# A change to a kernel

A Trainium2 kernel in raw Bass. Each change is traced through the code before it is run; then its result is given, and at the end why.

## The inputs

From the reference program:

~~~python
kernel_name = 'mk_metaformer_d2_conv_nchw96_r2_6967a9'
~~~

The reference program's inputs, by name, type and shape:

~~~text
x: float32 [4, 48, 64, 64]
L0_conv_in_w: float32 [96, 48]
L0_conv_in_b: float32 [96]
L0_conv_dw_w: float32 [96, 1, 3, 3]
L0_conv_dw_b: float32 [96]
L0_conv_x_proj_weight: float32 [4, 5, 96]
L0_conv_dt_projs_weight: float32 [4, 96, 3]
L0_conv_dt_projs_bias: float32 [4, 96]
L0_conv_A_logs: float32 [384, 1]
L0_conv_Ds: float32 [384]
L0_conv_ln_w: float32 [96]
L0_conv_ln_b: float32 [96]
L0_conv_out_w: float32 [48, 96]
L0_conv_out_b: float32 [48]
L0_ffn_W1: float32 [192, 48]
L0_ffn_b1: float32 [192]
L0_ffn_W2: float32 [48, 192]
L0_ffn_b2: float32 [48]
L1_conv_in_proj_w: float32 [192, 48]
L1_conv_conv2d_w: float32 [96, 1, 3, 3]
L1_conv_m_in_proj_w: float32 [192, 96]
L1_conv_m_conv1d_w: float32 [96, 1, 3]
L1_conv_m_conv1d_b: float32 [96]
L1_conv_m_x_proj_w: float32 [38, 96]
L1_conv_m_dt_proj_w: float32 [96, 6]
L1_conv_m_dt_proj_b: float32 [96]
L1_conv_m_A_log: float32 [96, 16]
L1_conv_m_D: float32 [96]
L1_conv_m_out_proj_w: float32 [96, 96]
L1_conv_out_proj_w: float32 [48, 96]
L1_ffn_W1: float32 [192, 48]
L1_ffn_b1: float32 [192]
L1_ffn_W2: float32 [48, 192]
L1_ffn_b2: float32 [48]
~~~

## The kernel

This version passes the check below. Parts that the changes do not touch are left out, as marked.

~~~python
from contextlib import ExitStack
import concourse.bass as bass
from concourse import mybir
F32 = mybir.dt.float32
BF16 = mybir.dt.bfloat16
F16 = mybir.dt.float16
F8 = mybir.dt.float8e5
ALU = mybir.AluOpType
ACT = mybir.ActivationFunctionType
B, C, H, W = 4, 48, 64, 64
T = H * W
DI = 96
K4 = 4
R0 = 3
NS = 16
R1 = 6
P = 128
J = DI // 32
ROWS = 8
CH = ROWS * W
NCH = T // CH
TC = 1024
# ... lines 23 to 26 left out
LOG_EXP_SET, LOG_SET, SILU_SET = "natural_log_exp_and_others", "natural_log", "silu_and_others"
SLOTS = 4
CS = 256
NCS = T // CS
LEAD = 4
def done(i):
    return i + 1 + LEAD
def freed(i, slots=2):
    return i + 1 - slots + LEAD
# ... lines 36 to 38 left out
def lead(eng, *sems):
    for sem in sems:
        eng.sem_inc(sem, LEAD)
def bcast(ap, n):
    return ap.unsqueeze(1).broadcast_to([ap.shape[0], n, ap.shape[1]])
class Mem:
    def __init__(self, nc, scope, sems):
        self.nc, self.scope, self.sems = nc, scope, sems
    def sb(self, name, shape, dtype=F32):
        return self.scope.enter_context(self.nc.sbuf_tensor(name, shape, dtype))
    def ps(self, name, shape, dtype=F32):
        return self.scope.enter_context(self.nc.psum_tensor(name, shape, dtype))
    def sem(self, name):
        handle = self.nc.alloc_semaphore(name=name)
        self.sems.append(handle)
        return handle
def weights_phase(nc, D, G, sems):
    with ExitStack() as scope:
# ... lines 57 to 62 left out
        out0 = m.sb("out0", [P, J, 2, P])
        lnw = m.sb("lnw", [P, J])
        lnb = m.sb("lnb", [P, J])
        outb = m.sb("outb", [P, 1])
        wf = [[m.sb(f"w1f{i}", [P, 4, DI]), m.sb(f"w2f{i}", [DI, 4, P]),
               m.sb(f"b1f{i}", [DI, 2]), m.sb(f"b2f{i}", [P, 1])] for i in range(2)]
# ... lines 69 to 77 stand in the diff
        cast = m.sem("w_cast")
        made = m.sem("w_made")
        split = m.sem("w_split")
        alog_exp = m.sem("w_alog_exp")
# ... lines 82 to 94 stand in the diff
        def _(sp):
            for dst, src in loads:
                sp.dma_start(dst, src).then_inc(loaded, 16)
            sp.wait_ge(filled, 2)
# ... lines 99 to 101 left out
            sp.dma_start(D["xpad"][:, C, 1:H + 1, :].rearrange("b r w -> b (r w)"), one[:]).then_inc(stored, 16)
# ... lines 103 to 108 left out
        def _(pool):
            nc.gpsimd.memset(zero[:], 0.0).then_inc(filled, 1)
            nc.gpsimd.memset(one[:], 1.0).then_inc(filled, 1)
        @block.scalar
        def _(act):
            act.preload_act_table_set(LOG_EXP_SET)
            act.wait_ge(loaded, 16 * len(loads))
            nc.scalar.activation(G["a1"][:], alog1[:], ACT.Exp).then_inc(alog_exp, 1)
        @block.tensor
        def _(pe):
            pe.wait_ge(loaded, 16 * len(loads))
# ... lines 120 to 125 stand in the diff
            nc.vector.tensor_tensor(G["conv0"][:], bcast(in0[:], 3), dw0[:], ALU.mult).then_inc(made, 1)
# ... lines 127 to 133 stand in the diff
                nc.vector.tensor_copy(G[f"w2_{i}"][:], wf[i][1][:], saturate=False).then_inc(made, 1)
                nc.vector.tensor_copy(b8[i][0][:], wf[i][2][:], saturate=False).then_inc(cast, 1)
                nc.vector.tensor_copy(b8[i][1][:], wf[i][3][:], saturate=False).then_inc(cast, 1)
            dve.wait_ge(cast, 4)
            for i in range(2):
                nc.vector.tensor_copy(G[f"b1_{i}"][:], b8[i][0][:]).then_inc(made, 1)
                nc.vector.tensor_copy(G[f"b2_{i}"][:], b8[i][1][:]).then_inc(made, 1)
# ... lines 141 to 148 left out
class Norm:
    def __init__(self, nc, m, G, tag, eps, q, sq, rs):
        self.nc, self.G, self.eps, self.q, self.sq, self.rs = nc, G, eps, q, sq, rs
        self.centred, self.squared, self.var, self.log, self.rstd = (
            m.sem(f"{tag}_{x}") for x in ("centred", "squared", "var", "log", "rstd"))
    def pe_centre(self, src, s):
        for p in range(2):
            last = self.nc.tensor.matmul(self.q[s][:, p, :], self.G["cmat"][:], src[:, p, :], start=True, stop=True)
# ... lines 157 to 160 left out
    def pe_var(self, pe, i, s):
        pe.wait_ge(self.squared, i + 1)
        for p in range(2):
            last = self.nc.tensor.matmul(self.q[s][:, 2 + p, :], self.G["omat"][:], self.sq[s][:, p, :],
# ... lines 165 to 178 left out
FFN_CHAIN = {"centre": 2.0, "square": 0.7, "var": 2.0, "rstd": 1.5, "quantise": 0.7, "hid0": 1.0, "hid16_0": 1.2,
# ... lines 180 to 182 left out
        self.nc, self.G, self.layer, self.q = nc, G, layer, q
# ... lines 184 to 189 left out
        self.x_ready, self.biased, self.hid8, self.out_mm, self.out16, self.outb, self.done = (
            m.sem(f"f{layer}_{x}") for x in ("x_ready", "biased", "hid8", "out_mm", "out16", "outb", "done"))
# ... lines 192 to 199 left out
        pe.nop(nofuse=True)
# ... lines 201 to 224 left out
        dve.nop(nofuse=True)
# ... lines 226 to 229 left out
        pe.nop(nofuse=True)
# ... lines 231 to 244 left out
def tokens(i, size=CH):
    return bass.ds(i * size, size)
def load_x(sp, tile, src, i, sem, size=CH):
    for bl in range(2):
        sp.dma_start(tile[64 * bl:64 * bl + C, :, :], src[bl::2, :, tokens(i, size)].rearrange("p c t -> c p t")).then_inc(sem, 16)
def store_x(sp, dst, tile, i, sem, size=CH):
    for bl in range(2):
        sp.dma_start(dst[bl::2, :, tokens(i, size)].rearrange("p c t -> c p t"), tile[64 * bl:64 * bl + C, :, :]).then_inc(sem, 16)
def store_xn(sp, xpad, tile, i, sem, size=CH):
# ... lines 254 to 257 left out
def load_dense(sp, tile, src, i, sem, size=CH):
    sp.dma_start(tile, src[:, :, tokens(i, size)].rearrange("b d t -> d b t")).then_inc(sem, 16)
def store_dense(sp, dst, tile, i, sem, size=CH):
    sp.dma_start(dst[:, :, tokens(i, size)].rearrange("b d t -> d b t"), tile[:]).then_inc(sem, 16)
def load_pack(sp, tile, src, i, sem, size=CH):
    sp.dma_start(tile[:], src[:, :, tokens(i, size)].rearrange("j p t -> p j t")).then_inc(sem, 16)
def store_pack(sp, dst, tile, i, sem, size=CH):
    sp.dma_start(dst[:, :, tokens(i, size)].rearrange("j p t -> p j t"), tile[:]).then_inc(sem, 16)
def load_unpacked(sp, tile, src, i, sem, size=CH):
# ... lines 267 to 269 left out
def store_unpacked(sp, dst, tile, i, sem, size=CH):
    for j in range(J):
        sp.dma_start(dst[j, :, tokens(i, size)].rearrange("(b d) t -> d b t", b=B),
                     tile[32 * j:32 * j + 32, :, :]).then_inc(sem, 16)
# ... lines 274 to 283 left out
def stages_of(chain, **stages):
    turn = sum(chain.values()) / SLOTS
    start, place = 0, {"load": (SLOTS, 0.5 * turn)}
    for name, length in chain.items():
        place[name] = (SLOTS - 1 - int(start // turn), start % turn)
        start += length
    return [(place[name][0], stage) for name, stage in sorted(stages.items(), key=lambda item: place[item[0]][1])]
def norm_phase(nc, D, G, sems):
    with ExitStack() as scope:
# ... lines 293 to 296 left out
        zeroed, ready = m.sem("n_zeroed"), m.sem("n_ready")
        loaded, stored = ([m.sem(f"n_{n}{s}") for s in range(SLOTS)] for n in ("loaded", "stored"))
        chain = {"centre": 2.0, "square": 1.0, "var": 2.0, "rstd": 1.5, "scale": 1.0, "store": 1.0}
        block = scope.enter_context(nc.Block())
        @block.gpsimd
        def _(pool):
            for s in range(SLOTS):
                nc.gpsimd.memset(x[s][:], 0.0).then_inc(zeroed, 1)
# ... lines 305 to 309 left out
            def load(sp, i, s):
                sp.wait_ge(norm.centred, freed(i, SLOTS))
                sp.nop(nofuse=True)
                load_x(sp, x[s], D["x"], i, loaded[s], CS)
            def store(sp, i, s):
                sp.wait_ge(ready, done(i))
                sp.nop(nofuse=True)
                store_xn(sp, D["xpad"], xn[s], i, stored[s], CS)
# ... lines 318 to 330 left out
        def _(act):
            act.preload_act_table_set(LOG_EXP_SET)
            in_flight(act, *stages_of(chain, square=norm.act_square, rstd=norm.act_rstd))
        @block.vector
        def _(dve):
            lead(dve, ready)
            def scale(dve, i, s):
                dve.wait_ge(stored[s], dma_done(i, s, 32, SLOTS))
                norm.dve_scale(dve, i, s, xn[s][:]).then_inc(ready, 1)
            in_flight(dve, *stages_of(chain, scale=scale))
def chunk_pairs(eng, step):
    with eng.Fori(0, NCH // 2 - 1) as pair:
        for s in range(2):
            step(2 * pair + s, s, True)
    for s in range(2):
        step(NCH - 2 + s, s, False)
def dma_done(i, s, n, slots=2):
    return (i - s) * (n // slots) + n
def over_pairs(eng, n, back, step):
    def run(i0, parts, start=None, end=None):
        for mth in parts:
            def at(d):
                c, part = divmod(mth + d, n)
                return None if c == start or c == end else (i0 + c, c % 2, part)
            step(at)
    run(0, range(back), start=-1)
    with eng.Fori(0, NCH // 2 - 1) as pair:
        run(2 * pair, range(back, 2 * n + back))
    run(NCH - 2, range(back, 2 * n + back), end=2)
def take(*stages):
    def step(at):
        for d, stage in stages:
            if at(-d) is not None:
                stage(*at(-d))
    return step
class Conv:
    def __init__(self, nc, m, tag, pairs, inner, taps, cv):
        self.nc, self.pairs, self.inner, self.taps, self.cv = nc, pairs, inner, taps, cv
        self.q, self.q1 = ([m.ps(f"{tag}_q{n}{r}", [DI, CH]) for r in range(2)] for n in ("c", "1"))
        self.low, self.acc = ([m.sb(f"{tag}_{n}{r}", [DI, CH]) for r in range(2)] for n in ("low", "acc"))
        self.inner_mm, self.low_out, self.pair_mm, self.tap, self.tapped = (
            m.sem(f"{tag}_{n}") for n in ("inner_mm", "low_out", "pair_mm", "tap", "tapped"))
# ... lines 373 to 376 left out
    def products(self, pe, s, b, u):
# ... lines 378 to 384 left out
        for tap in (1, 0, 2):
            o, i = COLUMNS[tap]
            last = self.nc.tensor.matmul(out[:, :, o], self.pairs[:, tap, :], src[:, :, i], start=(tap == 1), stop=(tap == 2))
# ... lines 388 to 396 left out
        acc, low, q = (t[:].rearrange("d (r w) -> d r w", w=W) for t in (self.acc[r], self.low[r], self.q[r]))
# ... lines 398 to 405 left out
def load_conv(sp, cv, xpad, i, sem):
    sp.dma_start(cv[0:C + 1, :, :],
                 xpad[:, :, bass.ds(i * ROWS, ROWS + 2), :].rearrange("b c r w -> c b (r w)")).then_inc(sem, 16)
    sp.dma_start(cv[64:64 + C + 1, :, 0:CH],
                 xpad[:, :, bass.ds(i * ROWS + 1, ROWS), :].rearrange("b c r w -> c b (r w)")).then_inc(sem, 16)
# ... lines 411 to 413 left out
        cv = [m.sb(f"a_cv{s}", [P, B, (ROWS + 2) * W]) for s in range(2)]
        z = [m.sb(f"a_z{s}", [DI, B, CH]) for s in range(2)]
        bc = [m.sb(f"a_bc{s}", [DI, 3, CH], BF16) for s in range(2)]
        rest = [m.sb(f"a_rest{s}", [DI, CH]) for s in range(2)]
        q = [m.ps(f"a_q{s}", [DI, CH]) for s in range(2)]
        zeroed, act_z, proj, hi, left, mid, lo = (
            m.sem(f"a_{n}") for n in ("zeroed", "act_z", "proj", "hi", "left", "mid", "lo"))
        loaded, stored = ([m.sem(f"a_{n}{s}") for s in range(2)] for n in ("loaded", "stored"))
        conv = Conv(nc, m, "a", G["conv0"], G["inner0"], G["c0_low"], cv)
        nst = 16 * (J + 2)
        block = scope.enter_context(nc.Block())
        @block.gpsimd
        def _(pool):
            for s in range(2):
                nc.gpsimd.memset(cv[s][:], 0.0).then_inc(zeroed, 1)
# ... lines 429 to 477 left out
            def split_hi(i, s, b):
                if b == B - 1:
                    act.wait_ge(proj, done(i))
                    nc.scalar.activation(bc[s][:, 0, :], q[s][:], ACT.Identity).then_inc(hi, 1)
            def split_mid(i, s, b):
                if b == B - 1:
                    act.wait_ge(left, done(i))
                    nc.scalar.activation(bc[s][:, 1, :], rest[s][:], ACT.Identity).then_inc(mid, 1)
# ... lines 486 to 493 left out
            def split_left(i, s, b):
                if b == B - 1:
                    dve.wait_ge(hi, done(i))
                    nc.vector.tensor_tensor(rest[s][:], q[s][:], bc[s][:, 0, :], ALU.subtract).then_inc(left, 1)
            def split_lo(i, s, b):
                if b == B - 1:
                    dve.wait_ge(mid, done(i))
                    nc.vector.tensor_tensor(bc[s][:, 2, :], rest[s][:], bc[s][:, 1, :], ALU.subtract).then_inc(lo, 1)
# ... lines 502 to 515 left out
        sp_l, dl, da, u, h, g = ([m.sb(f"b_{n}{s}", [P, TC]) for s in range(2)]
                                 for n in ("l", "dl", "da", "u", "h", "g"))
        q_dt = [m.ps(f"b_qdt{s}", [P, TC]) for s in range(2)]
# ... lines 519 to 530 left out
        block = scope.enter_context(nc.Block())
        def seen(tile, col, piece, parts=1, part=0):
# ... lines 533 to 566 left out
            def store(j):
                sp.wait_ge(summed, done(j))
                sp.nop(nofuse=True)
                sp.dma_start(D["y0"][bass.ds(j, 1)].rearrange("o p t -> (o p) t"), yrow[:]).then_inc(y_stored, 16)
# ... lines 571 to 696 left out
def back0_phase(nc, D, G, sems):
    with ExitStack() as scope:
# ... lines 699 to 703 left out
        zeroed, mean, centred, squared, var, log, rstd, normed, proj, x1, xn_ready = (
            m.sem(f"c_{n}") for n in ("zeroed", "mean", "centred", "squared", "var", "log", "rstd", "normed", "proj",
                                      "x1", "xn_ready"))
        loaded, stored, stored_n = ([m.sem(f"c_{n}{s}") for s in range(SLOTS)] for n in ("loaded", "stored", "stored_n"))
        ffn = Ffn(nc, m, G, 0, q, sq, rs)
        norm = Norm(nc, m, G, "c1n", EPS6, q, sq, rs)
        chain = {"y_mean": 3.0, "y_centre": 1.0, "y_square": 0.9, "y_var": 3.0, "y_rstd": 0.9, "y_norm": 1.0,
                 "proj": 5.0, "x1": 0.8, **FFN_CHAIN, "store": 0.5,
                 "n_centre": 2.0, "n_square": 0.7, "n_var": 2.0, "n_rstd": 1.5, "n_scale": 0.7, "n_store": 0.5}
        block = scope.enter_context(nc.Block())
        @block.gpsimd
        def _(pool):
            for s in range(SLOTS):
                nc.gpsimd.memset(xin[s][:], 0.0).then_inc(zeroed, 1)
# ... lines 718 to 723 left out
            def load(sp, i, s):
                sp.wait_ge(x1, freed(i, SLOTS))
                sp.nop(nofuse=True)
                load_x(sp, xin[s], D["x"], i, loaded[s], CS)
                load_pack(sp, y[s], D["y0"], i, loaded[s], CS)
            def store(sp, i, s):
                sp.wait_ge(ffn.done, done(i))
                sp.nop(nofuse=True)
                store_x(sp, D["x2"], x[s], i, stored[s], CS)
# ... lines 733 to 760 left out
                        last = nc.tensor.matmul(q[s][:, 2 + p, :], G["out0"][:, j, p, :], y[s][:, j, :],
                                                start=(j == 0), stop=(j == J - 1))
# ... lines 763 to 788 left out
        def _(dve):
# ... lines 790 to 801 left out
            def add(dve, i, s):
# ... lines 803 to 806 left out
            in_flight(dve, *stages_of(chain, y_centre=y_centre, y_norm=y_norm, x1=add_x, quantise=ffn.dve_quantise,
                                      hid8=ffn.dve_hidden, add=add, n_scale=n_scale))
def front1_phase(nc, D, G, sems):
    with ExitStack() as scope:
        m = Mem(nc, scope, sems)
        cv = [m.sb(f"d_cv{s}", [P, B, (ROWS + 2) * W]) for s in range(2)]
# ... lines 813 to 831 stand in the diff
            for s in range(2):
                sp.sem_inc(stored[s], nst)
                load_conv(sp, cv[s], D["xpad"], s, loaded[s])
            def step(i, s, more):
                last = B * i + B - 1
                if more:
                    sp.wait_ge(gate_mm, done(last))
                    sp.nop(nofuse=True)
                    load_conv(sp, cv[s], D["xpad"], i + 2, loaded[s])
                for ready, name, tile, store in ((gate, "gate1", gt, store_dense), (z_ready, "sz1", sz, store_unpacked),
                                                 (xm_ready, "xm1", xm, store_unpacked)):
# ... lines 843 to 848 stand in the diff
                sp.nop(nofuse=True)
# ... lines 850 to 876 stand in the diff
                conv.copy_low(act, b, B * i + b)
            def gate_of(i, s, b):
                if b == 0:
                    act.wait_ge(stored[s], dma_done(i, s, nst))
                act.wait_ge(gate_mm, done(B * i + b))
                nc.scalar.activation(gt[s][:, b, :], q_g[:], ACT.Silu).then_inc(gate, 1)
            def u_of(i, s, b):
                u = B * i + b
                act.wait_ge(u_mm, done(u))
                act.wait_ge(tapped1, freed(u))
                nc.scalar.activation(u1[s][:, b, 2:2 + CH], q_u[:], ACT.Identity).then_inc(u_out, 1)
            def xa_of(i, s, b):
                u = B * i + b
                act.wait_ge(conv.tapped, done(u))
                act.wait_ge(z_mm, freed(u))
# ... lines 892 to 904 stand in the diff
            def taps1(i, s, b):
                u, r = B * i + b, b % 2
                dve.wait_ge(u_out, freed(u, B))
                nc.vector.tensor_copy(u1[s][:, b, 0:2], u1[1 - s][:, b, CH:CH + 2]).then_inc(tail, 1)
                dve.wait_ge(u_out, done(u))
                dve.wait_ge(tail, done(u))
                dve.wait_ge(xm_ready, freed(u))
                nc.vector.tensor_scalar(acc1[r][:], u1[s][:, b, 0:CH], G["l1_c1w"][:, 0:1], None, ALU.mult).then_inc(tap1, 1)
                for tap in (1, 2):
# ... lines 914 to 1037 stand in the diff
        dl, du, xm, sz, y = ([m.sb(f"s_{n}{s}", [P, J, CH]) for s in range(2)] for n in ("dl", "du", "xm", "sz", "y"))
        bc = [m.sb(f"s_bc{s}", [DI, 4, CH], BF16) for s in range(2)]
        bs = [m.sb(f"s_bs{r}", [P, CH]) for r in range(2)]
        ub, h, g = ([m.sb(f"s_{n}{r}", [P, J, CH]) for r in range(2)] for n in ("ub", "h", "g"))
# ... lines 1042 to 1046 left out
        (cleared, d_made, b_mm, b_out, c_mm, da, ub_ready, scanned, kept, read, added, y_ready) = (
            m.sem(f"s_{n}") for n in ("cleared", "d_made", "b_mm", "b_out", "c_mm", "da", "ub_ready", "scanned", "kept",
                                      "read", "added", "y_ready"))
        loaded, stored = ([m.sem(f"s_{n}{s}") for s in range(2)] for n in ("loaded", "stored"))
        nld = 16 * (3 + 4)
        block = scope.enter_context(nc.Block())
        @block.sync
        def _(sp):
            def load(i, s):
                for part in range(3):
                    sp.dma_start(bc[s][32 * part:32 * part + 32, :, :],
                                 D["bc1"][part, :, tokens(i)].rearrange("(g r) t -> r g t", g=4)).then_inc(loaded[s], 16)
                for tile, name in ((dl, "delta1"), (du, "du1"), (xm, "xm1"), (sz, "sz1")):
                    load_pack(sp, tile[s], D[name], i, loaded[s])
# ... lines 1061 to 1063 left out
            def step(i, s, more):
                sp.wait_ge(y_ready, done(i))
                sp.nop(nofuse=True)
                if more:
                    load(i + 2, s)
                store_pack(sp, D["ym1"], y[s], i, stored[s])
# ... lines 1070 to 1107 left out
            def step(at):
                for d, part in ((-2, c_of), (1, b_of), (-3, add_up)):
                    if at(d) is not None:
                        part(*at(d))
# ... lines 1112 to 1136 left out
            def step(at):
                for d, part in ((1, b_out_of), (0, decay), (-1, keep)):
                    if at(d) is not None:
                        part(*at(d))
# ... lines 1141 to 1197 left out
def back1_phase(nc, D, G, sems):
    with ExitStack() as scope:
        m = Mem(nc, scope, sems)
        xin, x, sq, rs = ([m.sb(f"g_{n}{s}", [P, 2, CS]) for s in range(SLOTS)] for n in ("xin", "x", "sq", "rs"))
        y, gt = ([m.sb(f"g_{n}{s}", [DI, B, CS]) for s in range(SLOTS)] for n in ("y", "gt"))
        q = [m.ps(f"g_q{s}", [P, 4, CS]) for s in range(SLOTS)]
        zeroed, inner, gated, proj, x3 = (m.sem(f"g_{n}") for n in ("zeroed", "inner", "gated", "proj", "x3"))
        loaded, stored = ([m.sem(f"g_{n}{s}") for s in range(SLOTS)] for n in ("loaded", "stored"))
        ffn = Ffn(nc, m, G, 1, q, sq, rs)
        chain = {"inner": 3.5, "gate": 1.2, "proj": 3.5, "x3": 0.8, **FFN_CHAIN, "store": 0.5}
        block = scope.enter_context(nc.Block())
        @block.gpsimd
        def _(pool):
            for s in range(SLOTS):
                nc.gpsimd.memset(xin[s][:], 0.0).then_inc(zeroed, 1)
# ... lines 1213 to 1217 left out
            def load(sp, i, s):
                sp.wait_ge(x3, freed(i, SLOTS))
                sp.nop(nofuse=True)
                load_x(sp, xin[s], D["x2"], i, loaded[s], CS)
                load_unpacked(sp, y[s], D["ym1"], i, loaded[s], CS)
                load_dense(sp, gt[s][:], D["gate1"], i, loaded[s], CS)
            def store(sp, i, s):
                sp.wait_ge(ffn.done, done(i))
                sp.nop(nofuse=True)
                store_x(sp, D["out"], x[s], i, stored[s], CS)
# ... lines 1228 to 1232 left out
        def _(pe):
# ... lines 1234 to 1238 left out
                    last = nc.tensor.matmul(q[s][0:DI, b, :], G["l1_mout"][:], y[s][:, b, :], start=True, stop=True)
                last.then_inc(inner, 1)
            def project(pe, i, s):
                pe.wait_ge(gated, done(i))
                for p in range(2):
                    for bl in range(2):
                        last = nc.tensor.matmul(q[s][:, p, :], G["l1_out"][:, bl, :], y[s][:, 2 * p + bl, :],
# ... lines 1246 to 1253 left out
        def _(act):
            act.preload_act_table_set(LOG_EXP_SET)
            in_flight(act, *stages_of(chain, square=ffn.norm.act_square, rstd=ffn.norm.act_rstd,
                                      hid16_0=ffn.act_hidden0, hid16_1=ffn.act_hidden1, out16=ffn.act_out))
        @block.vector
        def _(dve):
            lead(dve, gated, x3, ffn.done)
            def gate(dve, i, s):
                dve.wait_ge(inner, done(i))
                nc.vector.tensor_tensor(y[s][:], q[s][0:DI, :, :], gt[s][:], ALU.mult).then_inc(gated, 1)
            def add_x(dve, i, s):
                dve.wait_ge(proj, done(i))
                dve.wait_ge(stored[s], dma_done(i, s, 32, SLOTS))
                nc.vector.tensor_tensor(x[s][:], q[s][:, 0:2, :], xin[s][:], ALU.add).then_inc(x3, 1)
            def add(dve, i, s):
                ffn.dve_out(dve, i, s, x[s][:])
            in_flight(dve, *stages_of(chain, gate=gate, x3=add_x, quantise=ffn.dve_quantise, hid8=ffn.dve_hidden, add=add))
KEPT = [("cmat", [P, P], F32), ("omat", [P, P], F32), ("o96", [P, P], F32), ("ident", [P, P], F32),
        ("selbc0", [DI, 2 * K4, P], BF16), ("seln", [DI, 8, P], BF16), ("eps", [P, 3], F32),
        ("conv0", [CIN, 3, DI], F32), ("conv1", [CIN, 3, DI], F32), ("inner0", [C + 1, DI], F32),
        ("inner1", [C + 1, DI], F32), ("c0_low", [DI, 3], F32), ("c1_low", [DI, 3], F32), ("l1_min_x", [DI, DI], F32),
# ... lines 1275 to 1282 stand in the diff
           ("bc0", [3, 32, T], BF16), ("dtw0", [3, B * R0 + 1, J * K4 * P], BF16), ("y0", [J, P, T], F32), ("x2", [B, C, T], F32), ("gate1", [B, DI, T], F32),
           ("xm1", [J, P, T], F32), ("sz1", [J, P, T], F32), ("bc1", [3, P, T], BF16), ("delta1", [J, P, T], F32),
           ("du1", [J, P, T], F32), ("ym1", [J, P, T], F32)]
def build(nc, D):
    for name, shape, dtype in SCRATCH:
# ... lines 1288 to 1294 stand in the diff
            with nc.Block() as block:
                @block.gpsimd
                def _(pool):
                    for sem in sems:
                        pool.sem_clear(sem)
            for sem in sems:
                nc.release_semaphore(sem)
def kernel(**inputs):
# ... lines 1303 to 1313 left out
    put = {"x": a["x"].reshape(B, C, T)}
# ... lines 1315 to 1320 left out
    put["eps"] = np.tile(np.array([[1e-5, 1e-6, 1.0]], f32), (P, 1))
# ... lines 1322 to 1354 left out
    dtw, dtb = a["L0_conv_dt_projs_weight"], a["L0_conv_dt_projs_bias"]
    l0_dt = np.zeros((B * R0 + 1, J, K4, B, 32), f32)
# ... lines 1357 to 1372 left out
    l0_out = np.zeros((B, 32, J, 2, 2, 64), f32)
# ... lines 1374 to 1382 left out
    for i in range(2):
# ... lines 1384 to 1393 left out
        put[f"f{i}_b2"] = x_column(a[f"L{i}_ffn_b2"])
    put["l1_alog"] = np.moveaxis(per_channel(a["L1_conv_m_A_log"].T), 0, 1)
    put["l1_min_x"] = a["L1_conv_m_in_proj_w"][:DI].T
    put["l1_min_z"] = a["L1_conv_m_in_proj_w"][DI:].T
# ... lines 1398 to 1416 stand in the diff
    for bl in range(2):
        l1_out[:, bl, bl, :C] = a["L1_conv_out_proj_w"].T
    put["l1_out"] = l1_out.reshape(DI, 2, P)
    nc = bacc.Bacc("TRN2", target_bir_lowering=False, num_devices=1)
    D, arrays = {}, {}
    for name, v in put.items():
        v = np.ascontiguousarray(v)
        arrays[f"in_{name}"] = v
        D[name] = nc.dram_tensor(f"in_{name}", list(v.shape), mybir.dt.from_np(v.dtype), kind="ExternalInput").ap()
    D["out"] = nc.dram_tensor("out_x", [B, C, T], F32, kind="ExternalOutput").ap()
# ... lines 1427 to 1429 left out
~~~

## The check

Each version is built for the chip and then run in the instruction-level simulator with its race detector on. The run must end, and the outputs must be finite and agree with the reference within bounds. A version can fail by a data race, a semaphore race, a deadlock, NaN or inf, wrong values, a read of memory that it has not written, or a refusal by the build. The simulator fills memory that was never written with NaN and refuses most reads of bytes that still belong to an earlier tile.

## Change 1, to the kernel above

~~~diff
--- before.py
+++ after.py
@@ -69,9 +69,11 @@
         b8 = [[m.sb(f"b1e{i}", [DI, 2], F8), m.sb(f"b2e{i}", [P, 1], F8)] for i in range(2)]
         dtw = m.sb("dtw", [B * R0 + 1, J * K4 * P])
         dt_parts = [m.sb(f"dt_part{i}", [B * R0 + 1, J * K4 * P], BF16) for i in range(3)]
+        dt1 = [m.sb(f"dt1_{n}", [R1, DI]) for n in ("in", "out")]
         zero = m.sb("zero", [P, 1024])
         one = m.sb("one", [B, T])
         ps = m.ps("ps_bias", [P, 1])
+        ps_dt = m.ps("ps_dt", [DI, DI])
         loaded = m.sem("w_loaded")
         filled = m.sem("w_filled")
         bias_mm = m.sem("w_bias_mm")
@@ -82,13 +84,13 @@
         stored = m.sem("w_stored")
         loads = [(in0[:], D["c0_in"]), (dw0[:], D["c0_dw"]), (in1[:], D["c1_in"]), (dw1[:], D["c1_dw"]),
                  (alog1[:], D["l1_alog"]),
-                 (out0[:], D["l0_out"]), (lnw[:], D["l0_lnw"]), (lnb[:], D["l0_lnb"]), (outb[:], D["l0_outb"]), (dtw[:], D["l0_dt"])]
+                 (out0[:], D["l0_out"]), (lnw[:], D["l0_lnw"]), (lnb[:], D["l0_lnb"]), (outb[:], D["l0_outb"]), (dtw[:], D["l0_dt"]), (dt1[0][:], D["l1_xdt"]), (dt1[1][:], D["l1_dtw"])]
         for i in range(2):
             loads += [(wf[i][0][:], D[f"f{i}_w1"]), (wf[i][1][:], D[f"f{i}_w2"]),
                       (wf[i][2][:], D[f"f{i}_b1"]), (wf[i][3][:], D[f"f{i}_b2"])]
         loads += [(G[k][:], D[k]) for k in ("cmat", "omat", "o96", "ident", "eps", "selbc0", "seln",
                                             "l0_dwb", "l0_xproj", "l1_gate", "l1_c1b", "l1_min_z", "l1_xbc",
-                                            "l1_xdt", "l1_dtw", "l1_D", "l1_mout", "l1_out", "l1_min_x", "l1_c1w", "c0_low", "c1_low")]
+                                            "l1_dtb", "l1_D", "l1_mout", "l1_out", "l1_min_x", "l1_c1w", "c0_low", "c1_low")]
         loads += [(G[f"inner{i}"][:], D[f"c{i}_in"][0:C + 1]) for i in range(2)]
         block = scope.enter_context(nc.Block())
         @block.sync
@@ -120,6 +122,7 @@
             for j in range(J):
                 last = nc.tensor.matmul(ps[:], out0[:, j, 0, :], lnb[:, j:j + 1], start=(j == 0), stop=(j == J - 1))
             last.then_inc(bias_mm, 1)
+            nc.tensor.matmul(ps_dt[:], dt1[0][:], dt1[1][:], start=True, stop=True).then_inc(bias_mm, 1)
         @block.vector
         def _(dve):
             dve.wait_ge(loaded, 16 * len(loads))
@@ -127,7 +130,8 @@
             nc.vector.tensor_tensor(G["conv1"][:], bcast(in1[:], 3), dw1[:], ALU.mult).then_inc(made, 1)
             for j in range(J):
                 nc.vector.tensor_scalar(G["out0"][:, j], out0[:, j], lnw[:, j:j + 1], None, ALU.mult).then_inc(made, 1)
-            dve.wait_ge(bias_mm, 1)
+            dve.wait_ge(bias_mm, 2)
+            nc.vector.tensor_copy(G["l1_dt"][:], ps_dt[:]).then_inc(made, 1)
             nc.vector.tensor_tensor(G["out0_bias"][:], ps[:], outb[:], ALU.add).then_inc(made, 1)
             for i in range(2):
                 nc.vector.tensor_copy(G[f"w1_{i}"][:], wf[i][0][:], saturate=False).then_inc(made, 1)
@@ -813,19 +817,38 @@
         xa, acc1 = ([m.sb(f"d_{n}{r}", [DI, CH]) for r in range(2)] for n in ("xa", "acc1"))
         u1 = [m.sb(f"d_u{s}", [DI, B, 2 + CH]) for s in range(2)]
         gt, xm, sz = ([m.sb(f"d_{n}{s}", [DI, B, CH]) for s in range(2)] for n in ("gt", "xm", "sz"))
-        q_g, q_u, q_z = (m.ps(f"d_q{n}", [DI, CH]) for n in ("g", "u", "z"))
+        ab, relu = ([m.sb(f"d_{n}{s}", [DI, B, CH]) for s in range(2)] for n in ("ab", "relu"))
+        e, w = (m.sb(f"d_{n}", [DI, B, CH]) for n in ("e", "w"))
+        bc = [m.sb(f"d_bc{s}", [P, 3, CH], BF16) for s in range(2)]
+        rest = m.sb("d_rest", [P, CH])
+        q_g, q_u, q_dt = (m.ps(f"d_q{n}", [DI, CH]) for n in ("g", "u", "dt"))
+        q_bc = m.ps("d_qbc", [P, CH])
         zeroed, xa_ready, gate_mm, gate, u_mm, u_out, tail, tap1, tapped1, xm_ready, z_mm, z_ready = (
             m.sem(f"d_{n}") for n in ("zeroed", "xa_ready", "gate_mm", "gate", "u_mm", "u_out", "tail", "tap1", "tapped1",
                                       "xm_ready", "z_mm", "z_ready"))
+        dt_mm, absd, clipped = (m.sem(f"d_{n}") for n in ("dt_mm", "absd", "clipped"))
+        bc_mm, hi, left, mid, lo, expd, one_e, lnd, lost, fixed, delta, driven = (
+            m.sem(f"d_{n}") for n in ("bc_mm", "hi", "left", "mid", "lo", "expd", "one_e", "lnd", "lost", "fixed",
+                                      "delta", "driven"))
         loaded, stored = ([m.sem(f"d_{n}{s}") for s in range(2)] for n in ("loaded", "stored"))
         conv = Conv(nc, m, "d", G["conv1"], G["inner1"], G["c1_low"], cv)
-        nst = 16 * (1 + 2 * J)
+        nst = 16 * (1 + 4 * J + 1)
         block = scope.enter_context(nc.Block())
         @block.gpsimd
         def _(pool):
             for s in range(2):
                 nc.gpsimd.memset(cv[s][:], 0.0).then_inc(zeroed, 1)
             nc.gpsimd.memset(u1[1][:], 0.0).then_inc(zeroed, 1)
+            lead(pool, fixed, driven)
+            def fix(i, s, b):
+                if b == B - 1:
+                    pool.wait_ge(lost, done(i))
+                    nc.gpsimd.tensor_tensor(ab[s][:], ab[s][:], w[:], ALU.subtract).then_inc(fixed, 1)
+            def drive(i, s, b):
+                if b == B - 1:
+                    pool.wait_ge(delta, done(i))
+                    nc.gpsimd.tensor_tensor(relu[s][:], ab[s][:], xm[s][:], ALU.mult).then_inc(driven, 1)
+            over_pairs(pool, B, 7, take((6, fix), (7, drive)))
         @block.sync
         def _(sp):
             sp.wait_ge(zeroed, 2)
@@ -843,6 +866,15 @@
                     sp.wait_ge(ready, done(last))
                     sp.nop(nofuse=True)
                     store(sp, D[name], tile[s], i, stored[s])
+                sp.wait_ge(lo, done(i))
+                sp.nop(nofuse=True)
+                sp.dma_start(D["bc1"][:, :, tokens(i)].rearrange("a r t -> r a t"), bc[s][:]).then_inc(stored[s], 16)
+                sp.wait_ge(delta, done(i))
+                sp.nop(nofuse=True)
+                store_unpacked(sp, D["delta1"], ab[s], i, stored[s])
+                sp.wait_ge(driven, done(i))
+                sp.nop(nofuse=True)
+                store_unpacked(sp, D["du1"], relu[s], i, stored[s])
             chunk_pairs(sp, step)
             for s in range(2):
                 sp.wait_ge(stored[s], (NCH // 2 + 1) * nst)
@@ -850,27 +882,39 @@
         @block.tensor
         def _(pe):
             conv.lead_pe(pe)
-            lead(pe, gate_mm, u_mm, z_mm)
+            lead(pe, gate_mm, u_mm, z_mm, dt_mm, bc_mm)
             def convolve(i, s, b):
                 if b == 0:
                     pe.wait_ge(loaded[s], dma_done(i, s, 32))
                 conv.products(pe, s, b, B * i + b)
             def gate_of(i, s, b):
-                pe.wait_ge(gate, done(B * i + b) - 1)
+                pe.wait_ge(z_ready, done(B * i + b) - 1)
                 nc.tensor.matmul(q_g[:], G["l1_gate"][:], cv[s][0:C, b, W:W + CH], start=True, stop=True).then_inc(gate_mm, 1)
             def inner(i, s, b):
                 u = B * i + b
                 pe.wait_ge(xa_ready, done(u))
                 pe.wait_ge(u_out, done(u) - 1)
                 nc.tensor.matmul(q_u[:], G["l1_min_x"][:], xa[b % 2][:], start=True, stop=True).then_inc(u_mm, 1)
-                pe.wait_ge(z_ready, done(u) - 1)
-                nc.tensor.matmul(q_z[:], G["l1_min_z"][:], xa[b % 2][:], start=True, stop=True).then_inc(z_mm, 1)
-            over_pairs(pe, B, 1, take((0, convolve), (0, gate_of), (1, inner)))
+                pe.wait_ge(gate, done(u))
+                nc.tensor.matmul(q_g[:], G["l1_min_z"][:], xa[b % 2][:], start=True, stop=True).then_inc(z_mm, 1)
+            def project(i, s, b):
+                u = B * i + b
+                pe.wait_ge(xm_ready, done(u))
+                pe.wait_ge(clipped, done(u) - 1)
+                nc.tensor.matmul(q_dt[:], G["l1_dt"][:], xm[s][:, b, :], start=True, stop=True).then_inc(dt_mm, 1)
+                if b == 0:
+                    pe.wait_ge(left, done(i) - 1)
+                last = nc.tensor.matmul(q_bc[:], G["l1_xbc"][:, b, :], xm[s][:, b, :], start=(b == 0), stop=(b == B - 1))
+                if b == B - 1:
+                    last.then_inc(bc_mm, 1)
+            over_pairs(pe, B, 2, take((0, convolve), (1, inner), (2, project), (0, gate_of)))
         @block.scalar
         def _(act):
             act.preload_act_table_set(SILU_SET)
-            lead(act, conv.low_out, xa_ready, gate, u_out, xm_ready, z_ready)
+            lead(act, conv.low_out, xa_ready, gate, u_out, xm_ready, z_ready, absd, hi, mid, expd, lnd)
             def xm_of(i, s, b):
+                if b == 0:
+                    act.wait_ge(driven, freed(i))
                 act.wait_ge(tapped1, done(B * i + b))
                 nc.scalar.activation(xm[s][:, b, :], acc1[b % 2][:], ACT.Silu, bias=G["l1_c1b"][:, 0:1]).then_inc(xm_ready, 1)
             def low(i, s, b):
@@ -892,13 +936,40 @@
                 nc.scalar.activation(xa[b % 2][:], conv.acc[b % 2][:], ACT.Silu).then_inc(xa_ready, 1)
             def z_of(i, s, b):
                 act.wait_ge(z_mm, done(B * i + b))
-                nc.scalar.activation(sz[s][:, b, :], q_z[:], ACT.Silu).then_inc(z_ready, 1)
-            over_pairs(act, B, 2, take((2, xm_of), (0, low), (0, gate_of), (1, u_of), (0, xa_of), (1, z_of)))
+                nc.scalar.activation(sz[s][:, b, :], q_g[:], ACT.Silu).then_inc(z_ready, 1)
+            def abs_of(i, s, b):
+                if b == 0:
+                    act.wait_ge(stored[s], dma_done(i, s, nst))
+                act.wait_ge(dt_mm, done(B * i + b))
+                nc.scalar.activation(ab[s][:, b, :], q_dt[:], ACT.Abs, bias=G["l1_dtb"][:, 0:1]).then_inc(absd, 1)
+            def split_hi(i, s, b):
+                if b == B - 1:
+                    act.wait_ge(bc_mm, done(i))
+                    nc.scalar.activation(bc[s][:, 0, :], q_bc[:], ACT.Identity).then_inc(hi, 1)
+            def split_mid(i, s, b):
+                if b == B - 1:
+                    act.wait_ge(left, done(i))
+                    nc.scalar.activation(bc[s][:, 1, :], rest[:], ACT.Identity).then_inc(mid, 1)
+            def exp_of(i, s, b):
+                if b == B - 1:
+                    act.preload_act_table_set(LOG_EXP_SET)
+                    act.wait_ge(absd, done(B * i + b))
+                    act.wait_ge(lost, done(i) - 1)
+                    nc.scalar.activation(e[:], ab[s][:], ACT.Exp, scale=-1.0).then_inc(expd, 1)
+                    act.preload_act_table_set(SILU_SET)
+            def log_of(i, s, b):
+                if b == B - 1:
+                    act.preload_act_table_set(LOG_SET)
+                    act.wait_ge(one_e, done(i))
+                    nc.scalar.activation(ab[s][:], w[:], ACT.Ln).then_inc(lnd, 1)
+                    act.preload_act_table_set(SILU_SET)
+            over_pairs(act, B, 5, take((3, abs_of), (2, xm_of), (0, low), (1, u_of), (1, z_of), (0, gate_of), (0, xa_of),
+                                       (3, split_hi), (4, split_mid), (4, exp_of), (5, log_of)))
         @block.vector
         def _(dve):
             dve.wait_ge(zeroed, 3)
             conv.lead_dve(dve)
-            lead(dve, tail, tap1, tapped1)
+            lead(dve, tail, tap1, tapped1, clipped, left, lo, one_e, lost, delta)
             def taps(i, s, b):
                 dve.wait_ge(xa_ready, freed(B * i + b))
                 conv.add_taps(dve, b, B * i + b)
@@ -914,124 +985,36 @@
                     dve.wait_ge(tap1, 2 * u + tap + LEAD)
                     nc.vector.scalar_tensor_tensor(acc1[r][:], u1[s][:, b, tap:tap + CH], G["l1_c1w"][:, tap:tap + 1],
                                                    acc1[r][:], ALU.mult, ALU.add).then_inc(tap1 if tap == 1 else tapped1, 1)
-            over_pairs(dve, B, 1, take((0, taps), (1, taps1)))
-def drive1_phase(nc, D, G, sems):
-    with ExitStack() as scope:
-        m = Mem(nc, scope, sems)
-        xm, ab, e, w, dl, du = ([m.sb(f"e_{n}{s}", [P, J, CS]) for s in range(SLOTS)]
-                                for n in ("xm", "ab", "e", "w", "dl", "du"))
-        dr = [m.sb(f"e_dr{s}", [33, CS]) for s in range(SLOTS)]
-        bc = [m.sb(f"e_bc{s}", [P, 3, CS], BF16) for s in range(SLOTS)]
-        rest = [m.sb(f"e_rest{s}", [P, CS]) for s in range(SLOTS)]
-        q = [m.ps(f"e_q{s}", [P, 4, CS]) for s in range(SLOTS)]
-        (filled, proj, hi, dr_ready, left, mid, lo, dt_mm, absd, expd, one_e, lnd, lost, fixed, delta, driven) = (
-            m.sem(f"e_{n}") for n in ("filled", "proj", "hi", "dr_ready", "left", "mid", "lo", "dt_mm", "absd", "expd",
-                                      "one_e", "lnd", "lost", "fixed", "delta", "driven"))
-        loaded, stored = ([m.sem(f"e_{n}{s}") for s in range(SLOTS)] for n in ("loaded", "stored"))
-        nst = 16 * 3
-        chain = {"proj": 2.6, "hi": 1.0, "left": 0.5, "mid": 0.4, "lo": 0.4, "bc_store": 0.1, "dt_mm": 1.4, "log": 6.0,
-                 "lost": 0.9, "fixed": 1.9, "delta": 0.9, "driven": 1.9, "store": 0.1}
-        block = scope.enter_context(nc.Block())
-        @block.sync
-        def _(sp):
-            for s in range(SLOTS):
-                sp.sem_inc(stored[s], nst)
-            def load(sp, i, s):
-                sp.wait_ge(driven, freed(i, SLOTS))
-                sp.nop(nofuse=True)
-                load_pack(sp, xm[s], D["xm1"], i, loaded[s], CS)
-            def bc_store(sp, i, s):
-                sp.wait_ge(lo, done(i))
-                sp.nop(nofuse=True)
-                sp.dma_start(D["bc1"][:, :, tokens(i, CS)].rearrange("a r t -> r a t"), bc[s][:]).then_inc(stored[s], 16)
-            def store(sp, i, s):
-                sp.wait_ge(delta, done(i))
-                sp.nop(nofuse=True)
-                store_pack(sp, D["delta1"], dl[s], i, stored[s], CS)
-                sp.wait_ge(driven, done(i))
-                sp.nop(nofuse=True)
-                store_pack(sp, D["du1"], du[s], i, stored[s], CS)
-            in_flight(sp, *stages_of(chain, load=load, bc_store=bc_store, store=store))
-            for s in range(SLOTS):
-                sp.wait_ge(stored[s], (NCS // SLOTS + 1) * nst)
-                sp.nop(nofuse=True)
-        @block.tensor
-        def _(pe):
-            lead(pe, proj, dt_mm)
-            pe.wait_ge(filled, 2 * SLOTS)
-            def project(pe, i, s):
-                pe.wait_ge(loaded[s], dma_done(i, s, 16, SLOTS))
-                pe.wait_ge(delta, freed(i, SLOTS))
-                for j in range(J):
-                    nc.tensor.matmul(q[s][:, 0, :], G["l1_xbc"][:, j, :], xm[s][:, j, :],
-                                     start=(j == 0), stop=(j == J - 1))
-                for j in range(J):
-                    last = nc.tensor.matmul(q[s][0:B * R1, 1, :], G["l1_xdt"][:, j, :], xm[s][:, j, :],
-                                            start=(j == 0), stop=(j == J - 1))
-                last.then_inc(proj, 1)
-            def dt_of(pe, i, s):
-                pe.wait_ge(dr_ready, done(i))
-                pe.wait_ge(left, done(i))
-                for j in range(J):
-                    last = nc.tensor.matmul(q[s][:, 1 + j, :], G["l1_dtw"][:, j, :], dr[s][:], start=True, stop=True)
-                last.then_inc(dt_mm, 1)
-            in_flight(pe, *stages_of(chain, proj=project, dt_mm=dt_of))
-        @block.scalar
-        def _(act):
-            lead(act, hi, dr_ready, mid, absd, expd, one_e, lnd)
-            def copy_out(act, i, s):
-                act.wait_ge(proj, done(i))
-                act.wait_ge(stored[s], dma_done(i, s, nst, SLOTS))
-                nc.scalar.activation(dr[s][0:B * R1, :], q[s][0:B * R1, 1, :], ACT.Identity).then_inc(dr_ready, 1)
-                nc.scalar.activation(bc[s][:, 0, :], q[s][:, 0, :], ACT.Identity).then_inc(hi, 1)
-            def middle(act, i, s):
-                act.wait_ge(left, done(i))
-                nc.scalar.activation(bc[s][:, 1, :], rest[s][:], ACT.Identity).then_inc(mid, 1)
-            def log(act, i, s):
-                act.wait_ge(dt_mm, done(i))
-                act.wait_ge(delta, freed(i, SLOTS))
-                nc.scalar.activation(ab[s][:], q[s][:, 1:4, :], ACT.Abs).then_inc(absd, 1)
-                act.wait_ge(absd, done(i))
-                nc.scalar.activation(e[s][:], ab[s][:], ACT.Exp, scale=-1.0).then_inc(expd, 1)
-                act.wait_ge(expd, done(i))
-                nc.scalar.activation(w[s][:], e[s][:], ACT.Identity, bias=G["eps"][:, 2:3]).then_inc(one_e, 1)
-                act.preload_act_table_set(LOG_SET)
-                act.wait_ge(one_e, done(i))
-                nc.scalar.activation(ab[s][:], w[s][:], ACT.Ln).then_inc(lnd, 1)
-            in_flight(act, *stages_of(chain, hi=copy_out, mid=middle, log=log))
-        @block.gpsimd
-        def _(pool):
-            for s in range(SLOTS):
-                nc.gpsimd.memset(dr[s][:], 0.0).then_inc(filled, 1)
-            pool.wait_ge(filled, SLOTS)
-            for s in range(SLOTS):
-                nc.gpsimd.memset(dr[s][32:33, :], 1.0).then_inc(filled, 1)
-            lead(pool, fixed, driven)
-            def fix(pool, i, s):
-                pool.wait_ge(lost, done(i))
-                nc.gpsimd.tensor_tensor(ab[s][:], ab[s][:], w[s][:], ALU.subtract).then_inc(fixed, 1)
-            def drive(pool, i, s):
-                pool.wait_ge(delta, done(i))
-                nc.gpsimd.tensor_tensor(du[s][:], dl[s][:], xm[s][:], ALU.mult).then_inc(driven, 1)
-            in_flight(pool, *stages_of(chain, fixed=fix, driven=drive))
-        @block.vector
-        def _(dve):
-            lead(dve, left, lo, lost, delta)
-            def split_left(dve, i, s):
-                dve.wait_ge(hi, done(i))
-                nc.vector.tensor_tensor(rest[s][:], q[s][:, 0, :], bc[s][:, 0, :], ALU.subtract).then_inc(left, 1)
-            def split_lo(dve, i, s):
-                dve.wait_ge(mid, done(i))
-                nc.vector.tensor_tensor(bc[s][:, 2, :], rest[s][:], bc[s][:, 1, :], ALU.subtract).then_inc(lo, 1)
-            def rounding(dve, i, s):
-                dve.wait_ge(lnd, done(i))
-                nc.vector.scalar_tensor_tensor(w[s][:], w[s][:], -1.0, e[s][:], ALU.add, ALU.subtract).then_inc(lost, 1)
-            def softplus(dve, i, s):
-                dve.wait_ge(fixed, done(i))
-                dve.wait_ge(driven, freed(i, SLOTS))
-                nc.vector.scalar_tensor_tensor(dl[s][:], q[s][:, 1:4, :], 0.0, ab[s][:], ALU.max,
-                                               ALU.add).then_inc(delta, 1)
-            in_flight(dve, *stages_of(chain, left=split_left, lo=split_lo, lost=rounding, delta=softplus))
+            def clip(i, s, b):
+                if b == 0:
+                    dve.wait_ge(stored[s], dma_done(i, s, nst))
+                dve.wait_ge(absd, done(B * i + b))
+                nc.vector.tensor_scalar(relu[s][:, b, :], q_dt[:], G["l1_dtb"][:, 0:1], 0.0, ALU.add,
+                                        ALU.max).then_inc(clipped, 1)
+            def add_one(i, s, b):
+                if b == B - 1:
+                    dve.wait_ge(expd, done(i))
+                    dve.wait_ge(fixed, done(i) - 1)
+                    nc.vector.tensor_scalar(w[:], e[:], 1.0, None, ALU.add).then_inc(one_e, 1)
+            def rounding(i, s, b):
+                if b == B - 1:
+                    dve.wait_ge(lnd, done(i))
+                    nc.vector.scalar_tensor_tensor(w[:], w[:], -1.0, e[:], ALU.add, ALU.subtract).then_inc(lost, 1)
+            def softplus(i, s, b):
+                if b == B - 1:
+                    dve.wait_ge(fixed, done(i))
+                    nc.vector.tensor_tensor(ab[s][:], ab[s][:], relu[s][:], ALU.add).then_inc(delta, 1)
+            def split_left(i, s, b):
+                if b == B - 1:
+                    dve.wait_ge(hi, done(i))
+                    dve.wait_ge(lo, done(i) - 1)
+                    nc.vector.tensor_tensor(rest[:], q_bc[:], bc[s][:, 0, :], ALU.subtract).then_inc(left, 1)
+            def split_lo(i, s, b):
+                if b == B - 1:
+                    dve.wait_ge(mid, done(i))
+                    nc.vector.tensor_tensor(bc[s][:, 2, :], rest[:], bc[s][:, 1, :], ALU.subtract).then_inc(lo, 1)
+            over_pairs(dve, B, 7, take((3, clip), (4, split_left), (5, split_lo), (5, add_one), (6, rounding), (7, softplus),
+                                       (0, taps), (1, taps1)))
 def scan1_phase(nc, D, G, sems):
     with ExitStack() as scope:
         m = Mem(nc, scope, sems)
@@ -1275,8 +1258,8 @@
         ("l1_c1w", [DI, 3], F32),
         ("l0_dwb", [DI, 1], F32), ("l0_xproj", [DI, B, DI], F32), ("out0", [P, J, 2, P], F32),
         ("out0_bias", [P, 1], F32), ("a1", [P, J, NS], F32), ("l1_gate", [C, DI], F32), ("l1_c1b", [DI, 1], F32),
-        ("l1_min_z", [DI, DI], F32), ("l1_xbc", [P, J, P], F32), ("l1_xdt", [P, J, B * R1], F32),
-        ("l1_dtw", [33, J, P], F32), ("l1_D", [P, J], F32), ("l1_mout", [DI, DI], F32), ("l1_out", [DI, 2, P], F32)]
+        ("l1_min_z", [DI, DI], F32), ("l1_xbc", [DI, B, P], F32), ("l1_dt", [DI, DI], F32), ("l1_dtb", [DI, 1], F32),
+         ("l1_D", [P, J], F32), ("l1_mout", [DI, DI], F32), ("l1_out", [DI, 2, P], F32)]
 KEPT += [(f"{n}_{i}", s, t) for i in range(2) for n, s, t in
          (("w1", [P, 4, DI], F8), ("w2", [DI, 4, P], F8), ("b1", [DI, 2], F32), ("b2", [P, 1], F32))]
 SCRATCH = [("xpad", [B, C + 1, H + 2, W], F32), ("z0", [J, P, T], F32), ("dt0", [3, B * K4 * R0, T], BF16),
@@ -1288,7 +1271,7 @@
         D[name] = nc.dram_tensor(f"scratch_{name}", shape, dtype, kind="Internal").ap()
     with ExitStack() as whole:
         G = {name: whole.enter_context(nc.sbuf_tensor(f"k_{name}", shape, dtype)) for name, shape, dtype in KEPT}
-        for phase in (weights_phase, norm_phase, conv0_phase, scan0_phase, back0_phase, front1_phase, drive1_phase,
+        for phase in (weights_phase, norm_phase, conv0_phase, scan0_phase, back0_phase, front1_phase,
                       scan1_phase, back1_phase):
             sems = []
             phase(nc, D, G, sems)
@@ -1398,19 +1381,13 @@
     put["l1_c1w"] = a["L1_conv_m_conv1d_w"].reshape(DI, 3)
     put["l1_c1b"] = a["L1_conv_m_conv1d_b"].reshape(DI, 1)
     xp1 = a["L1_conv_m_x_proj_w"]
-    xbc = np.zeros((B, 32, J, 4, B, 8), f32)
-    xdt = np.zeros((B, 32, J, B, R1), f32)
-    dt1 = np.zeros((33, J, B, 32), f32)
+    xbc = np.zeros((DI, B, 4, B, 8), f32)
     for b in range(B):
-        for j in range(J):
-            ch = slice(32 * j, 32 * j + 32)
-            xdt[b, :, j, b] = xp1[:R1, ch].T
-            for g in range(4):
-                xbc[b, :, j, g, b] = xp1[R1 + 8 * g:R1 + 8 * g + 8, ch].T
-            dt1[R1 * b:R1 * b + R1, j, b] = a["L1_conv_m_dt_proj_w"][ch].T
-            dt1[32, j, b] = a["L1_conv_m_dt_proj_b"][ch]
-    put["l1_xbc"], put["l1_xdt"] = xbc.reshape(P, J, P), xdt.reshape(P, J, B * R1)
-    put["l1_dtw"] = dt1.reshape(33, J, P)
+        for g in range(4):
+            xbc[:, b, g, b] = xp1[R1 + 8 * g:R1 + 8 * g + 8].T
+    put["l1_xbc"] = xbc.reshape(DI, B, P)
+    put["l1_xdt"], put["l1_dtw"] = xp1[:R1], a["L1_conv_m_dt_proj_w"].T
+    put["l1_dtb"] = a["L1_conv_m_dt_proj_b"].reshape(DI, 1)
     put["l1_D"] = per_channel(a["L1_conv_m_D"]).T
     put["l1_mout"] = a["L1_conv_m_out_proj_w"].T
     l1_out = np.zeros((DI, 2, 2, 64), f32)
~~~

### Trace

1. Hunks in order.
 - weights_phase buffers: adds `dt1` (two [6, 96] SBUF tiles) and `ps_dt` ([96, 96] fp32, one PSUM bank).
 - weights_phase loads: two more for `dt1`; `l1_xdt` and `l1_dtw` leave the G loads and `l1_dtb` enters.
 - weights_phase PE: one matmul into `ps_dt`, incrementing `bias_mm`. DVE: waits for 2 and copies to `G["l1_dt"]`, incrementing `made`.
 - front1 buffers: adds `ab`, `relu`, `e`, `w`, `bc`, `rest`, `q_dt`, `q_bc`; drops `q_z`; adds fifteen semaphores; `nst` becomes 16*14.
 - front1 pool: new loop `over_pairs(pool, B, 7, ...)`. SP: three more stores. PE: back 1 becomes 2, adding `project`; z shares `q_g`.
 - front1 ACT: back 2 becomes 5, adding abs, splits, exp and log. DVE: back 1 becomes 7, adding seven stages.
 - drive1_phase is removed, along with its entry in the phase list.
 - KEPT and the host arrays: `l1_xbc` is now [96, 4, 128]; `l1_dt` and `l1_dtb` are new.

2. weights_phase. Does each new name have a writer? `dt1[0]` is xp1[:6], [6, 96], and `dt1[1]` is [6, 96]; the contraction over 6 partitions gives lhsT.T @ rhs = [96, 96], which fits `ps_dt`. PE waits for all loads through `16 * len(loads)`. `bias_mm` gets 1 from the bias group and 1 from the new matmul, so `dve.wait_ge(bias_mm, 2)` covers both. The two PSUM tiles are separate tensors. Any final wait on `made` stands in omitted lines.

3. PSUM in front1. Conv has q and q1, two each (4 banks); `q_g`, `q_u`, `q_dt`, `q_bc` make 8 × 2 KiB = 16 KiB. It fits exactly. In SBUF, the new tiles take 32768 + 16384 + 6144 + 2048 = 57344 bytes. The listed phase tiles sum to about 160 KB and KEPT to about 21 KB, against about 208 KiB usable on the Trainium skill's SBUF page, so space is not close.

4. Operands. The pool ops read and write only SBUF (`ab`, `w`, `relu`, `xm`), so the PSUM ban is respected. DVE `clip` has one PSUM tensor input plus a pointer scalar; `split_left` has one PSUM and one SBUF input. All start at partition 0. These are legal.

5. Store count: 1 dense + J each for sz, xm, delta, du (12) + 1 for bc = 14 = 1 + 4*3 + 1. `nst` agrees.

6. PE sharing of `q_g`. `gate_of` for u waits `z_ready` at done(u) - 1 = u + 4, that is, z of u - 1 has been read. The z matmul for u waits `gate` at done(u), so the gate result has been read. The take order puts inner (lag 1) before gate_of (lag 0), so z(u-1) precedes gate(u). Ordered.

7. Now the software pipeline itself. `over_pairs` is unchanged:
 `c, part = divmod(mth + d, n)`
 `return None if c == start or c == end else (i0 + c, c % 2, part)`
 with `run(0, range(back), start=-1)`. Only c = -1 is masked. Lags up to 4 never go lower: at mth = 0, d = -4, divmod(-4, 4) = (-1, 0). What of lag 5? divmod(-5, 4) = (-2, 3). c = -2 is not -1, so `at(-5)` returns (-2, 0, 3), which is not None. The part is 3 = B - 1, the very value on which the new stages act.

8. DVE, mth = 0, by hand. `(3, clip)`: (-1, 1), masked. `(4, split_left)`: (-1, 0), masked. `(5, split_lo)`: called with i = -2, s = 0, b = 3. It enters `if b == B - 1`, runs `dve.wait_ge(mid, done(i))` with done(-2) = -2 + 1 + 4 = 3. ACT's `lead(act, ... mid ...)` has put `mid` at 4, so the wait passes. The instruction `nc.vector.tensor_tensor(bc[s][:, 2, :], rest[:], bc[s][:, 1, :], ALU.subtract)` then runs.

9. Has anything written `rest` or `bc[0][:, 1, :]`? The writer of `rest` is `split_left`, whose first trip is at mth = 4 + 3 = 7. The writer of `bc[0][:, 1, :]` is `split_mid` on ACT, likewise at mth = 7. The pool memsets cover only `cv` and `u1[1]`. So the first DVE stage instruction of front1 reads bytes that this phase has never written, bytes which earlier phases used or which are NaN.

10. The same happens next: `(5, add_one)` at mth = 0 is called with i = -2; `expd` needs 3 and holds 4, `fixed` needs 2 and holds 4, so it reads unwritten `e`. At mth = 1 `rounding` (lag 6, -5 again) and pool `fix` run for i = -2; at mth = 2 `softplus` and `drive` do. ACT with back = 5 issues `log_of(-2, 0, 3)` at mth = 0.

11. Are these trips ordered among themselves? Pool `fix(-2)` waits `lost` at 3, met by the lead of 4, and reads `w` and writes `ab[0]` directly after the memsets, while DVE `add_one(-2)` writes `w`. Nothing orders these two, so a data race accompanies the stale reads. But `fix(-2)` itself also reads `ab[0]`, never written. The surplus increments further leave `lo`, `one_e`, `lost`, `fixed`, `lnd` one ahead for the rest of the phase, so later waits pass one chunk early.

12. The tail. `run(NCH - 2, range(back, 2 * n + back), end=2)` masks only c = 2. With back = 7, mth reaches 14; at lag 0, mth = 12 gives c = 3, chunk 9, so `taps(9, 1, 0)` with u = 36 is called. It waits `xa_ready` at freed(36) = 39. PE with back 2 ends at mth 9 and stays in c ≤ 2; ACT with back 5 reaches mth 12, c = 3, and also calls lag-0 stages for chunk 9, whose gate matmul (`gate_mm` at done(36) = 41 against 32 + 4) never comes. The phase would hang, if reached.

13. Could the deciding condition be different in omitted lines? `over_pairs` and `take` are printed whole and outside the diff, so no line closes this.

14. Weighing: three faults follow from lags above 4. The tail hang is certain but last. The pool/DVE race on `w` is real, yet both sides are instructions that begin by reading unwritten bytes. The earliest and schedule-independent event is the read at DVE mth = 0 of `rest` and `bc[0]`. The forecast is a failure on a read of memory never written, or still holding earlier data; a race report is the nearest alternative.

Verdict before the run: it reads memory that it has not written, or goes out of bounds (chance of passing: 3 in 100).

### Result

The version read memory that it had not written, or went out of bounds.

~~~text
RuntimeError: Attempt to read data for sbuf tensor d_rest (id: 194) accessed memory that's uninitialized
~~~

## Trying a fix

Steps 7 to 9 hold: `d_rest` is the `rest` that `split_lo` reads for i = -2. The mask needs inequalities at both ends. Two wait cycles hidden behind it, `gate_of` awaiting `delta1` stores and `project` awaiting `left`, need separate store counts and another PE order.

~~~diff
--- before.py
+++ after.py
@@ -356,5 +356,7 @@
             def at(d):
                 c, part = divmod(mth + d, n)
-                return None if c == start or c == end else (i0 + c, c % 2, part)
+                before = start is not None and c <= start
+                after = end is not None and c >= end
+                return None if before or after else (i0 + c, c % 2, part)
             step(at)
     run(0, range(back), start=-1)
@@ -831,7 +833,7 @@
             m.sem(f"d_{n}") for n in ("bc_mm", "hi", "left", "mid", "lo", "expd", "one_e", "lnd", "lost", "fixed",
                                       "delta", "driven"))
-        loaded, stored = ([m.sem(f"d_{n}{s}") for s in range(2)] for n in ("loaded", "stored"))
+        loaded, stored, stored_d = ([m.sem(f"d_{n}{s}") for s in range(2)] for n in ("loaded", "stored", "stored_d"))
         conv = Conv(nc, m, "d", G["conv1"], G["inner1"], G["c1_low"], cv)
-        nst = 16 * (1 + 4 * J + 1)
+        nst = 16 * (1 + 2 * J)
         block = scope.enter_context(nc.Block())
         @block.gpsimd
@@ -853,4 +855,6 @@
         def _(sp):
             sp.wait_ge(zeroed, 2)
+            for s in range(2):
+                sp.sem_inc(stored_d[s], nst)
             for s in range(2):
                 sp.sem_inc(stored[s], nst)
@@ -869,13 +873,15 @@
                 sp.wait_ge(lo, done(i))
                 sp.nop(nofuse=True)
-                sp.dma_start(D["bc1"][:, :, tokens(i)].rearrange("a r t -> r a t"), bc[s][:]).then_inc(stored[s], 16)
+                sp.dma_start(D["bc1"][:, :, tokens(i)].rearrange("a r t -> r a t"), bc[s][:]).then_inc(stored_d[s], 16)
                 sp.wait_ge(delta, done(i))
                 sp.nop(nofuse=True)
-                store_unpacked(sp, D["delta1"], ab[s], i, stored[s])
+                store_unpacked(sp, D["delta1"], ab[s], i, stored_d[s])
                 sp.wait_ge(driven, done(i))
                 sp.nop(nofuse=True)
-                store_unpacked(sp, D["du1"], relu[s], i, stored[s])
+                store_unpacked(sp, D["du1"], relu[s], i, stored_d[s])
             chunk_pairs(sp, step)
             for s in range(2):
+                sp.wait_ge(stored_d[s], (NCH // 2 + 1) * nst)
+                sp.nop(nofuse=True)
                 sp.wait_ge(stored[s], (NCH // 2 + 1) * nst)
                 sp.nop(nofuse=True)
@@ -908,5 +914,5 @@
                 if b == B - 1:
                     last.then_inc(bc_mm, 1)
-            over_pairs(pe, B, 2, take((0, convolve), (1, inner), (2, project), (0, gate_of)))
+            over_pairs(pe, B, 2, take((0, convolve), (1, inner), (0, gate_of), (2, project)))
         @block.scalar
         def _(act):
@@ -940,5 +946,5 @@
             def abs_of(i, s, b):
                 if b == 0:
-                    act.wait_ge(stored[s], dma_done(i, s, nst))
+                    act.wait_ge(stored_d[s], dma_done(i, s, nst))
                 act.wait_ge(dt_mm, done(B * i + b))
                 nc.scalar.activation(ab[s][:, b, :], q_dt[:], ACT.Abs, bias=G["l1_dtb"][:, 0:1]).then_inc(absd, 1)
@@ -988,5 +994,5 @@
             def clip(i, s, b):
                 if b == 0:
-                    dve.wait_ge(stored[s], dma_done(i, s, nst))
+                    dve.wait_ge(stored_d[s], dma_done(i, s, nst))
                 dve.wait_ge(absd, done(B * i + b))
                 nc.vector.tensor_scalar(relu[s][:, b, :], q_dt[:], G["l1_dtb"][:, 0:1], 0.0, ALU.add,
@@ -1004,4 +1010,5 @@
                 if b == B - 1:
                     dve.wait_ge(fixed, done(i))
+                    dve.wait_ge(clipped, done(B * i + b))
                     nc.vector.tensor_tensor(ab[s][:], ab[s][:], relu[s][:], ALU.add).then_inc(delta, 1)
             def split_left(i, s, b):
~~~

Inequalities mask c = -2 and c = 3. Each store group has seven DMAs, so `nst` is 112 for both semaphores. `gate_of` no longer waits for `delta1`, whose `log_of` follows it, and PE issues `gate_mm` before `project` waits for `left`, whose `hi` follows that gate. The `clipped` wait orders the last `relu` write before `softplus`. Remaining risks are an unseen wait in left-out Conv lines, activation-table membership, and numerical bounds; the traced waits otherwise close, which favours a pass. Chance of passing: 77 in 100.

The patched version passed the check.

The run confirms that the patched version meets the check; it was not run on a chip. The patch cures the fault: phantom trips are no longer traced. The two wait cycles rest on the code alone, as does the added `clipped` wait, since no run tested their hunks separately. The fused phase stays, but in each PE step `project` now follows `gate_of` and so its wait for `z_ready`. `scan1_phase` also tests `at(d)`, but the lines that call its steps are left out.

## Why change 1 failed

The rule comes from the code: a stage must be skipped for every chunk outside the loop, whereas an equality test skips one chunk on each side. Before the change, front1 used lags of at most 2, so c never fell below -1. A chip would be harmed too: phantom trips add increments to semaphores, and in the tail scalar's `gate_of` for chunk 9 would need a `gate_mm` that never comes (not run).

The trace in hindsight. The forecast was right. Steps 7 to 9 decided it: the unmasked -2, the wait met by the lead, and the late writer.

Step 1 is false in "adding seven stages": vector gains six, namely `clip`, `add_one`, `rounding`, `softplus`, `split_left` and `split_lo`.

The failing run stopped before the pool and vector race of step 11 and the tail hang of step 12, so neither is shown by it. Step 14 counts "three faults" and misses two wait cycles. The one at `gate_of` and the `delta1` stores would close only once the mask is mended: step 11 omits that `delta` and `driven` also run one ahead, and those surplus increments let the stores pass. The other is closed in the version as run. By the code, PE at mth 6 waits in `project` for `left` of chunk 0, while scalar reaches `split_hi` of chunk 0 only after a `gate_of` whose matmul PE issues after that `project`. That stop comes well before the tail. The patched version has neither cycle, and its mask drops both the negative trips and those with c of 2 or more.

Step 2 left open whether there is any final wait on `made`, because lines are omitted; step 13 rightly found `over_pairs` and `take` printed whole.

To carry over. When a change raises the lags of a software-pipelined loop helper, evaluate its skip condition at the largest lag on the first trips and at the smallest lag on the last trips, since an equality test on one chunk index fails once a lag exceeds the parts per chunk. Check also whether semaphore leads let such a phantom trip through its waits, and follow each new wait across the engines in stage order, since a cycle may stand behind the first fault.
